# A change to a kernel

A Trainium2 kernel in raw Bass. Each change is traced through the code before it is run; then its result is given, and at the end why.

## The inputs

From the reference program:

~~~python
kernel_name = 'mk_decoder_postln_d4_seqx_r4_c4b520'
~~~

The reference program's inputs, by name, type and shape:

~~~text
x: float32 [8, 256, 256]
ctx_1024: float32 [8, 77, 256]
L0_attn_qkv_w: float32 [256, 768]
L0_attn_qkv_b: float32 [768]
L0_attn_w1_write: float32 [256, 64]
L0_attn_w2_write: float32 [256, 64]
L0_attn_w1_read: float32 [256, 64]
L0_attn_w2_read: float32 [256, 64]
L0_attn_kv_geo_w: float32 [256, 512]
L0_attn_out_w: float32 [256, 256]
L0_attn_out_b: float32 [256]
L0_attn_kv_gate: float32 []
L0_attn_mem_scale: float32 [16]
L0_attn_decay_logits: float32 [16]
L0_xattn_ln1_w: float32 [256]
L0_xattn_ln1_b: float32 [256]
L0_xattn_ln2_w: float32 [256]
L0_xattn_ln2_b: float32 [256]
L0_xattn_Wq: float32 [256, 1024]
L0_xattn_Wkv: float32 [256, 2048]
L0_xattn_Wo: float32 [1024, 256]
L0_ffn_router_w: float32 [256, 8]
L0_ffn_w1: float32 [8, 256, 256]
L0_ffn_w2: float32 [8, 256, 256]
L0_ffn_shared_gate_up: float32 [256, 512]
L0_ffn_shared_down: float32 [256, 256]
L0_ffn_shared_gate_w: float32 [256, 1]
L1_attn_Wq: float32 [256, 256]
L1_attn_bq: float32 [256]
L1_attn_Wk: float32 [256, 256]
L1_attn_bk: float32 [256]
L1_attn_Wv: float32 [256, 256]
L1_attn_bv: float32 [256]
L1_xattn_ln1_g: float32 [256]
L1_xattn_ln1_b: float32 [256]
L1_xattn_ln2_g: float32 [256]
L1_xattn_ln2_b: float32 [256]
L1_xattn_Wq: float32 [256, 1024]
L1_xattn_Wkv: float32 [256, 2048]
L1_xattn_Wo: float32 [1024, 256]
L1_ffn_expert_sel: float32 [16, 256]
L1_ffn_keys: float32 [16, 256, 64]
L1_ffn_values: float32 [16, 64, 256]
L1_ffn_route_scale: float32 [1]
L2_attn_Wq_w: float32 [256, 256]
L2_attn_Wq_b: float32 [256]
L2_attn_Wk_w: float32 [256, 256]
L2_attn_Wk_b: float32 [256]
L2_attn_Wv_w: float32 [256, 256]
L2_attn_Wv_b: float32 [256]
L2_attn_Wo_w: float32 [256, 256]
L2_attn_Wo_b: float32 [256]
L2_xattn_Wq: float32 [256, 256]
L2_xattn_bq: float32 [256]
L2_xattn_Wk: float32 [256, 256]
L2_xattn_bk: float32 [256]
L2_xattn_Wv: float32 [256, 256]
L2_xattn_bv: float32 [256]
L2_xattn_Wp: float32 [256, 256]
L2_xattn_bp: float32 [256]
L2_ffn_rhs: float32 [256, 256]
L3_attn_W_in: float32 [1024, 256]
L3_attn_b_in: float32 [1024]
L3_attn_W_gate: float32 [512, 256]
L3_attn_b_gate: float32 [512]
L3_attn_W_out: float32 [256, 512]
L3_attn_b_out: float32 [256]
L3_attn_A_log: float32 [512, 16]
L3_attn_B_mat: float32 [512, 16]
L3_attn_C_mat: float32 [512, 16]
L3_attn_D_vec: float32 [512]
L3_xattn_Wq: float32 [256, 256]
L3_xattn_bq: float32 [256]
L3_xattn_Wk: float32 [256, 256]
L3_xattn_bk: float32 [256]
L3_xattn_Wv: float32 [256, 256]
L3_xattn_bv: float32 [256]
L3_xattn_Wo: float32 [256, 256]
L3_xattn_bo: float32 [256]
L3_ffn_gate_w: float32 [256, 8]
L3_ffn_w1: float32 [8, 256, 1024]
L3_ffn_w2: float32 [8, 1024, 256]
~~~

## The kernel

This version passes the check below. Parts that the changes do not touch are left out, as marked.

~~~python
from contextlib import ExitStack
import numpy as np
import concourse.bass as bass
from concourse import mybir
F32 = mybir.dt.float32
BF16 = mybir.dt.bfloat16
I32 = mybir.dt.int32
U32 = mybir.dt.uint32
ALU = mybir.AluOpType
ACT = mybir.ActivationFunctionType
AX = mybir.AxisListType
P = 128
# ... lines 13 to 55 left out
PACK = [
# ... lines 57 to 62 left out
    columns([("keys", C * 1024), ("values", 8 * 256), ("sel", C * 16), ("route_scale", 1)]),
# ... lines 64 to 72 left out
SCAN_COLS = sum(n for _, n in SCAN.values())
# ... lines 74 to 77 left out
def tail_dve(nc, S, dve, meanwhile=None):
# ... lines 79 to 82 left out
        last = nc.vector.bn_aggr(S.mv[:, tt, :], S.bst[:, tt, :])
# ... lines 84 to 91 left out
        last = nc.vector.tensor_scalar(S.yn[:, tt, :], S.ysb[:, tt, :], S.mv[:, tt, 0:1], S.rstd[:, tt:tt + 1],
                                       ALU.subtract, ALU.mult)
    last.then_inc(S.yn_ready_pe, 1)
    dve.drain().then_inc(S.yn_ready_pool, 1)
def pool_rstd(nc, S, pool):
    pool.wait_ge(S.ln_stat, 1)
    pool.sem_inc(S.ln_stat, -1)
    nc.gpsimd.tensor_scalar(S.rstd[:], S.mv[:, :, 1], EPS, None, ALU.add)
    pool.drain()
    nc.gpsimd.tensor_tensor(S.rstd[:], S.rstd[:], part(S.const, CONST, "neg_half")[:, 0:TT], ALU.pow)\
        .then_inc(S.ln_rstd, 1)
def tail_pool(nc, S, pool, b):
    pool_rstd(nc, S, pool)
# ... lines 105 to 121 left out
def pool_residual(nc, S, pool, b, bias=None):
# ... lines 123 to 131 left out
def dve_output(nc, S, dve, slot, meanwhile=None):
# ... lines 133 to 140 left out
def sync_x(nc, S, sp, b):
    sp.wait_ge(S.xc_free, 1)
    sp.sem_inc(S.xc_free, -1)
    sp.dma_start(S.xc[:, :, 1:1 + T], S.x_t[:, :, bass.ds(b * T, T)]).then_inc(S.xc_ready, 16)
def prefetch(nc, S, sp, k):
    if k < len(PACK):
        n = sum(w for _, w in PACK[k].values())
        sp.dma_start(S.arena[k % 2][:, 0:n], S.packs[k]).then_inc(S.weights_ready[k], 16)
def pe_units(nc, S, pe, n_units, scores, transposes, product, o_slot, beside, before=()):
    for u in range(n_units + 1):
# ... lines 151 to 165 left out
        if u in beside:
            beside[u]()
# ... lines 168 to 171 left out
def dve_units(nc, S, dve, n_units, row_max, evacuate, normalise, beside):
# ... lines 173 to 176 left out
    for u in range(n_units):
# ... lines 178 to 184 left out
        if u in beside:
            beside[u]()
# ... lines 187 to 191 left out
def act_units(nc, S, act, n_units, exps, evacuate, beside):
    for u in range(n_units):
        if u >= 1:
            act_exps(S, act, exps, u)
        if u in beside:
            beside[u]()
# ... lines 198 to 200 left out
def attention16(nc, S, k, scale, mask=None, cross=False, out=True, geometry=False):
    W, TB = S.arena[k % 2], PACK[k]
    units = [(qt, g) for qt in range(TT) for g in range(H // HU)]
    NU = len(units)
# ... lines 205 to 214 left out
    with ExitStack() as ctx:
# ... lines 216 to 245 left out
        def _(sp):
            def inputs(b):
                sync_x(nc, S, sp, b)
                if cross:
                    sp.dma_start(cc[:], S.ctx_t[:, :, bass.ds(b * CTX, CTX)]).then_inc(S.xc_ready, 16)
# ... lines 251 to 256 left out
        def _(pe):
# ... lines 258 to 272 left out
            def scores(u):
                qt, g = units[u]
                keys = key_range(qt)
                n = len(keys) * kn
                for at, t, m in heads_of(u):
                    h = g * HU + t
                    last = nc.tensor.matmul(S.R[:, u % 2, at], q_t[:, h // HT, qt * P:(qt + 1) * P],
                                            k_own[:, h // HT, h % HT:h % HT + m, keys[0] * kn:keys[0] * kn + n],
# ... lines 281 to 287 left out
            def transposes(u, half):
# ... lines 289 to 294 left out
                if u >= NU - 2 and half == 0:
# ... lines 296 to 302 left out
            def product(u):
                qt, g = units[u]
                keys = key_range(qt)
                if u == NU - 1:
                    pe.sem_inc(S.t_free[0], 1)
                    pe.sem_inc(S.t_free[1], 1)
                for t in range(4):
                    for i, key in enumerate(keys):
                        last = nc.tensor.matmul(S.O[:, o_slot(u), t * VA16:(t + 1) * VA16],
                                                prob_t[0:kn, u % 2, t // 2, i, t % 2, :], v[0:kn, key, g * HU + t, :],
                                                start=(i == 0), stop=(i == len(keys) - 1))
                return last
            def queries():
                if not geometry:
                    pe.wait_ge(S.xc_ready, 32 if cross else 16)
                    pe.sem_inc(S.xc_ready, -(32 if cross else 16))
                pe.wait_ge(S.r_free[0], 1)
                pe.sem_inc(S.r_free[0], -1)
                transposed(S.R[:, 0, :], wq, S.xc[:, :, 1:1 + T]).then_inc(S.q_full, 1)
            def keys(t):
                if t == 0:
                    pe.wait_ge(S.r_free[1], 1)
                    pe.sem_inc(S.r_free[1], -1)
                wk = part(W, TB, "wk", C)
                for c in range(C):
                    last = nc.tensor.matmul(S.R[:, 1, t * BANK:t * BANK + key_tiles * kn], wk[:, c, t * P:(t + 1) * P], src[:, c, :],
                                            start=(c == 0), stop=(c == C - 1))
                last.then_inc(S.k_full if t == 0 else S.k_full_act, 1)
            def values():
                pe.wait_ge(S.t_free[0], 1)
                pe.sem_inc(S.t_free[0], -1)
                wv = part(W, TB, "wv", C)
                for i in range(key_tiles):
                    for c in range(C):
                        last = nc.tensor.matmul(S.T[0:kn, 0, i * D:(i + 1) * D], src[:, c, i * kn:(i + 1) * kn],
                                                wv[:, c, :], start=(c == 0), stop=(c == C - 1))
                last.then_inc(S.v_full, 1)
            def naturals(i):
                tt, slot = i % 4 // 2, i % 2
                if i == 0:
                    pe.wait_ge(S.xc_ready, 16)
                    pe.sem_inc(S.xc_ready, -16)
# ... lines 345 to 360 left out
            def naturals_amid(first, n):
                if first == 0:
                    pe.sem_inc(S.r_free[0], 1)
                    pe.sem_inc(S.r_free[1], 1)
                for i in range(first, first + n):
# ... lines 366 to 380 left out
            def incidences(first):
                if first == 0:
# ... lines 383 to 388 left out
                for u, (qt, g) in list(enumerate(units))[first:first + NU // 2]:
# ... lines 390 to 445 left out
            if geometry:
                beside = {0: lambda: naturals_amid(0, 3), 1: lambda: naturals_amid(3, 3), 2: lambda: naturals_amid(6, 2), NU - 2: queries}
# ... lines 448 to 450 left out
                queries()
                lines_transposed()
                incidences(0)
                incidences(NU // 2)
                gated_keys_transposed()
            else:
                before = {}
                beside = {NU - 2: queries, NU - 1: lambda: keys(0), NU: values}
                queries()
                keys(0)
                values()
                keys(1)
            first_scores()
            with pe.Fori(0, B - 1):
                pe_units(nc, S, pe, NU, scores, transposes, product, o_slot, beside, before)
                if geometry:
                    lines_transposed()
                output(None if geometry else lambda: keys(1))
                if geometry:
                    incidences(0)
                    tail_pe(nc, S, pe, 1)
                    incidences(NU // 2)
# ... lines 473 to 477 left out
            pe_units(nc, S, pe, NU, scores, transposes, product, o_slot, {}, {})
# ... lines 479 to 481 left out
        def _(act):
# ... lines 483 to 516 left out
            def naturals_amid(first, n):
                for i in range(first, first + n):
# ... lines 519 to 527 left out
            def incidences(first):
                for u, (qt, g) in list(enumerate(units))[first:first + NU // 2]:
# ... lines 530 to 547 left out
            def keys():
                act.wait_ge(S.k_full_act, 1)
                act.sem_inc(S.k_full_act, -1)
                act.sem_inc(S.xc_free, 1)
                for h in range(HT):
                    nc.scalar.activation(k_own[:, 1, h, :], S.R[:, 1, BANK:BANK + key_tiles * kn], ACT.Identity,
                                         bias=bk_own[:, h:h + 1], scale=part(S.const, CONST, "head")[:, h:h + 1])
                act.drain().then_inc(S.k_sb, 1)
# ... lines 556 to 561 left out
            if geometry:
# ... lines 563 to 565 left out
                incidences(NU // 2)
                gates()
            else:
                act.wait_ge(S.setup_dve, 1)
                act.sem_inc(S.setup_dve, -1)
                keys()
            act_exps(S, act, exps, 0)
            beside = {}
            if geometry:
                beside = {1: lambda: naturals_amid(0, 3), 2: lambda: naturals_amid(3, 3), 3: lambda: naturals_amid(6, 2)}
            with act.Fori(0, B - 1) as b:
                act_units(nc, S, act, NU, exps, evacuate, beside)
                if geometry:
# ... lines 579 to 582 left out
                    incidences(NU // 2)
                    gates()
                    act_exps(S, act, exps, 0)
                else:
                    attention_transposed()
                    keys()
                    act_exps(S, act, exps, 0)
                    tail_act(nc, S, act, 1, b)
            act_units(nc, S, act, NU, exps, evacuate, {})
# ... lines 592 to 597 left out
        def _(dve):
# ... lines 599 to 631 left out
            def queries():
                dve.wait_ge(S.q_full, 1)
                dve.sem_inc(S.q_full, -1)
                for t in range(C):
                    last = nc.vector.tensor_scalar(q_t[:, t, :], S.R[:, 0, t * T:(t + 1) * T], bq[:, t:t + 1], scale,
                                                   ALU.add, ALU.mult)
                last.then_inc(S.r_free[0], 1)
                if geometry:
                    dve.sem_inc(S.xc_free, 1)
            own = part(S.const, CONST, "head").unsqueeze(2).to_broadcast([P, HT, key_tiles * kn])
            def keys():
                dve.wait_ge(S.k_full, 1)
                dve.sem_inc(S.k_full, -1)
                nc.vector.scalar_tensor_tensor(
                    k_own[:, 0, :, :], S.R[:, 1, 0:key_tiles * kn].unsqueeze(1).to_broadcast([P, HT, key_tiles * kn]),
                    part(W, TB, "bk")[:, 0:1], own, ALU.add, ALU.mult).then_inc(S.r_free[1], 1)
# ... lines 648 to 652 left out
            def values():
                dve.wait_ge(S.v_full, 1)
                dve.sem_inc(S.v_full, -1)
                bv = part(W, TB, "bv").rearrange("p (h d) -> p h d", h=H)
                for i in range(key_tiles):
                    last = nc.vector.tensor_tensor(v[0:kn, i, :, 0:DH16],
                                                   S.T[0:kn, 0, i * D:(i + 1) * D].rearrange("p (h d) -> p h d", h=H),
                                                   bv[0:kn], ALU.add)
                last.then_inc(S.t_free[0], 1)
# ... lines 662 to 745 left out
            if geometry:
                for tt in range(TT):
                    naturals(tt)
                queries()
# ... lines 750 to 754 left out
                beside = {1: lambda: naturals(0), 2: lambda: naturals(1), 3: line_norms, NU - 2: queries, NU - 1: unit_lines}
            else:
                beside = {NU - 2: queries}
                queries()
                nc.vector.tensor_scalar(bk_own[:], part(S.const, CONST, "head"), part(W, TB, "bk")[:, 1:2], None, ALU.mult)\
                    .then_inc(S.setup_dve, 1)
                keys()
                values()
            first_maxima()
            with dve.Fori(0, B - 1):
                dve_units(nc, S, dve, NU, row_max, evacuate, normalise, beside)
# ... lines 766 to 771 left out
                else:
                    values()
                    keys()
                    output(first_maxima)
            dve_units(nc, S, dve, NU, row_max, evacuate, normalise, {})
# ... lines 777 to 797 left out
def perceiver(nc, S, k):
    W, TB = S.arena[k % 2], PACK[k]
    HP = H // 2
    units = [(qt, hp) for qt in range(TT) for hp in range(HP)]
    NU = len(units)
    LATENTS = 4
# ... lines 804 to 807 left out
    with ExitStack() as ctx:
# ... lines 809 to 819 left out
        v = sb("v", [P, 3, H, VA64])
        prob = sb("prob", [P, 2, 2, XK])
        prob_t = sb("prob_t", [P, 2, 2, 3, P])
        neg_max = sb("neg_max", [P, 2, 2])
        rec = sb("rec", [P, 2, 2])
        attn = sb("attn", [P, TT, XI])
        attn_t = sb("attn_t", [P, XI // P, T])
        block = ctx.enter_context(nc.Block())
        @block.sync
        def _(sp):
            for t, n in LC:
                sp.dma_start(ctx_n[0:n, t, :], S.ctx_dram[t * P:t * P + n, :]).then_inc(S.ctx_ready, 16)
            def context(b):
                sp.wait_ge(S.ctx_nt_ready, 1)
                sp.sem_inc(S.ctx_nt_ready, -1)
                sp.dma_start(keys_in[:, :, 0:CTX], ctx_nt[:, :, bass.ds(b * CTX, CTX)]).then_inc(S.xc_ready, 16)
            context(0)
            prefetch(nc, S, sp, k + 1)
            with sp.Fori(1, B) as b:
                context(b)
            sp.wait_ge(S.ctx_nt_ready, 1)
            sp.sem_inc(S.ctx_nt_ready, -1)
        @block.tensor
        def _(pe):
            wq, wkv, wo = part(W, TB, "wq", C), part(W, TB, "wkv", C), part(W, TB, "wo", XI // P)
            pe.wait_ge(S.weights_ready[k], 16)
            def context():
                pe.wait_ge(S.ctx_norm_ready, 1)
                pe.sem_inc(S.ctx_norm_ready, -1)
                for t, n in LC:
                    pe.wait_ge(S.o_free[t % 2], 1)
                    pe.sem_inc(S.o_free[t % 2], -1)
                    for c in range(C):
                        last = nc.tensor.transpose(S.O[:, t % 2, c * P:c * P + n], ctx_n[0:n, t, c * P:(c + 1) * P], S.ident[0:n, 0:n])
                    last.then_inc(S.yt_full, 1)
            def scores(u):
                qt, hp = units[u]
                for i in range(2):
                    last = nc.tensor.matmul(S.R[:, u % 2, i * BANK:i * BANK + XK],
                                            q_t[XD * i:XD * (i + 1), hp, qt * P:(qt + 1) * P],
                                            k_t[XD * i:XD * (i + 1), hp, :], start=True, stop=True)
                return last
            def transposes(u, i):
                if u == 0 and i == 0:
                    pe.wait_ge(S.t_free[0], 1)
                    pe.sem_inc(S.t_free[0], -1)
                    pe.wait_ge(S.t_free[1], 1)
                    pe.sem_inc(S.t_free[1], -1)
                if u >= NU - 2 and i == 0:
                    pe.sem_inc(S.r_free[u % 2], 1)
                for c, n, first in KC:
                    last = nc.tensor.transpose(S.T[0:n, i, c * P:(c + 1) * P], prob[:, u % 2, i, first:first + n], S.ident)
                return last
            def product(u):
                qt, hp = units[u]
                if u == NU - 1:
                    pe.sem_inc(S.t_free[0], 1)
                    pe.sem_inc(S.t_free[1], 1)
                for i in range(2):
                    for c, n, first in KC:
                        last = nc.tensor.matmul(S.O[:, o_slot(u), i * VA64:(i + 1) * VA64], prob_t[0:n, u % 2, i, c, :],
                                                v[0:n, c, 2 * hp + i, :], start=(c == 0), stop=(c == len(KC) - 1))
                return last
            def latents():
                pe.wait_ge(S.lat_ready, 1)
                pe.sem_inc(S.lat_ready, -1)
                for tt in range(TT):
                    pe.wait_ge(S.o_free[tt], 1)
                    pe.sem_inc(S.o_free[tt], -1)
                    for c in range(C):
                        last = nc.tensor.transpose(S.O[:, tt, c * P:(c + 1) * P], lat[:, tt, c * P:(c + 1) * P], S.ident)
                    last.then_inc(S.lt_full, 1)
            def queries(j):
                if j == 0:
                    pe.wait_ge(S.lat_t_ready, 1)
                    pe.sem_inc(S.lat_t_ready, -1)
                pe.wait_ge(S.r_free[j], 1)
                pe.sem_inc(S.r_free[j], -1)
                for i in range(4):
                    for c in range(C):
# ... lines 900 to 909 stand in the diff
                    for i in range(2):
                        for c in range(C):
                            last = nc.tensor.matmul(S.R[:, j % 2, i * BANK:i * BANK + XK], wkv[:, c, (2 * j + i) * P:(2 * j + i + 1) * P],
                                                    keys_in[:, c, :], start=(c == 0), stop=(c == C - 1))
                    last.then_inc(S.k_full, 1)
            def values():
                for kc, n, first in KC:
                    pe.wait_ge(S.r_free[kc % 2], 1)
                    pe.sem_inc(S.r_free[kc % 2], -1)
                    for hv in range(2):
                        for c in range(C):
                            last = nc.tensor.matmul(S.R[0:n, kc % 2, hv * BANK:(hv + 1) * BANK], keys_in[:, c, first:first + n],
                                                    wkv[:, c, XI + hv * BANK:XI + (hv + 1) * BANK], start=(c == 0), stop=(c == C - 1))
                    last.then_inc(S.v_full, 1)
            def attention_transposed():
                pe.wait_ge(S.o_free[0], 1)
                pe.sem_inc(S.o_free[0], -1)
                pe.wait_ge(S.o_free[1], 1)
                pe.sem_inc(S.o_free[1], -1)
                for j in range(4):
                    pe.wait_ge(S.t_free[j % 2], 1)
                    pe.sem_inc(S.t_free[j % 2], -1)
                    for c in range(2):
                        for qt in range(TT):
                            last = nc.tensor.transpose(S.T[:, j % 2, (c * TT + qt) * P:(c * TT + qt + 1) * P],
                                                       attn[:, qt, (2 * j + c) * P:(2 * j + c + 1) * P], S.ident)
                    last.then_inc(S.at_full, 1)
            def output():
                pe.wait_ge(S.t_free[0], 1)
                pe.sem_inc(S.t_free[0], -1)
                pe.wait_ge(S.t_free[1], 1)
                pe.sem_inc(S.t_free[1], -1)
                pe.sem_inc(S.t_free[0], 1)
                pe.sem_inc(S.t_free[1], 1)
                for qt in range(TT):
                    for c in range(XI // P):
                        last = nc.tensor.matmul(S.O[:, 0, qt * D:(qt + 1) * D], attn_t[:, c, qt * P:(qt + 1) * P], wo[:, c, :],
                                                start=(c == 0), stop=(c == XI // P - 1))
                last.then_inc(S.y_full, 1)
            def first_scores():
                pe.wait_ge(S.r_free[0], 1)
                pe.sem_inc(S.r_free[0], -1)
                pe.wait_ge(S.r_free[1], 1)
                pe.sem_inc(S.r_free[1], -1)
                pe.wait_ge(S.k_sb, 1)
# ... lines 955 to 968 stand in the diff
                attention_transposed()
                keys(2)
                output()
                values()
                first_scores()
                tail_pe(nc, S, pe, 1)
            pe_units(nc, S, pe, NU, scores, transposes, product, o_slot, {})
            attention_transposed()
            output()
            tail_pe(nc, S, pe, 1)
        @block.scalar
        def _(act):
            act.wait_ge(S.weights_ready[k], 16)
            def exps(u):
                for i in range(2):
                    last = nc.scalar.activation(prob[:, u % 2, i, :], S.R[:, u % 2, i * BANK:i * BANK + XK], ACT.Exp,
                                                bias=neg_max[:, u % 2, i:i + 1])
                return last
            def evacuate(u):
                nc.scalar.activation(prob_t[:, u % 2, 1, 0:2, :].rearrange("p c q -> p (c q)"), S.T[:, 1, 0:2 * P], ACT.Copy)
                return nc.scalar.activation(prob_t[0:CTX, u % 2, 1, 2, :], S.T[0:CTX, 1, 2 * P:3 * P], ACT.Copy)
            def latents():
                for tt in range(TT):
                    act.wait_ge(S.lt_full, 1)
                    act.sem_inc(S.lt_full, -1)
                    nc.scalar.activation(keys_in[:, :, CTX + tt * P:CTX + (tt + 1) * P],
                                         S.O[:, tt, 0:2 * P].rearrange("p (c t) -> p c t", c=C), ACT.Copy)\
                        .then_inc(S.o_free[tt], 1)
                act.drain().then_inc(S.lat_t_ready, 1)
            def keys(first):
                for j in range(first, first + 2):
                    act.wait_ge(S.k_full, 1)
                    act.sem_inc(S.k_full, -1)
                    nc.scalar.activation(k_t[:, 2 * j:2 * j + 2, :],
                                         S.R[:, j % 2, :].rearrange("p (i n) -> p i n", i=2)[:, :, 0:XK], ACT.Copy)\
                        .then_inc(S.r_free[j % 2], 1)
                if first:
                    act.drain().then_inc(S.k_sb, 1)
            def attention_transposed():
                for j in range(4):
                    act.wait_ge(S.at_full, 1)
                    act.sem_inc(S.at_full, -1)
                    nc.scalar.activation(attn_t[:, 2 * j:2 * j + 2, :], S.T[:, j % 2, :].rearrange("p (c t) -> p c t", c=2),
                                         ACT.Copy).then_inc(S.t_free[j % 2], 1)
            latents()
            for t, n in LC:
                act.wait_ge(S.yt_full, 1)
                act.sem_inc(S.yt_full, -1)
                last = nc.scalar.activation(ctx_nt[:, :, t * P:t * P + n],
                                            S.O[:, t % 2, 0:2 * P].rearrange("p (c t) -> p c t", c=C)[:, :, 0:n], ACT.Copy)
                last.then_inc(S.o_free[t % 2], 1)
            act.drain().then_inc(S.ctx_nt_ready, 1)
            keys(0)
            keys(2)
            act_exps(S, act, exps, 0)
            with act.Fori(0, B - 1) as b:
                act_units(nc, S, act, NU, exps, evacuate, {LATENTS + 3: latents})
                keys(0)
                attention_transposed()
                keys(2)
                act_exps(S, act, exps, 0)
                tail_act(nc, S, act, 1, b)
            act_units(nc, S, act, NU, exps, evacuate, {})
            attention_transposed()
            tail_act(nc, S, act, 1, B - 1)
        @block.vector
        def _(dve):
            dve.wait_ge(S.weights_ready[k], 16)
            nc.vector.memset(v[:, :, :, XD:VA64], 1.0)
            def row_max(u):
                return nc.vector.tensor_reduce(neg_max[:, u % 2, :],
                                               S.R[:, u % 2, :].rearrange("p (i n) -> p i n", i=2)[:, :, 0:XK],
                                               AX.X, ALU.max, negate=True)
            def evacuate(u):
                nc.vector.tensor_copy(prob_t[:, u % 2, 0, 0:2, :].rearrange("p c q -> p (c q)"), S.T[:, 0, 0:2 * P])
                return nc.vector.tensor_copy(prob_t[0:CTX, u % 2, 0, 2, :], S.T[0:CTX, 0, 2 * P:3 * P])
            def normalise(u):
                qt, hp = units[u]
                o = S.O[:, o_slot(u), 0:2 * VA64].rearrange("p (i d) -> p i d", i=2)
                nc.vector.reciprocal(rec[:, u % 2, :], o[:, :, XD])
                dve.drain()
                nc.vector.tensor_tensor(attn[:, qt, hp * P:(hp + 1) * P].rearrange("p (i d) -> p i d", i=2),
                                        o[:, :, 0:XD], rec[:, u % 2, :].unsqueeze(2).to_broadcast([P, 2, XD]), ALU.mult)\
                    .then_inc(S.o_free[o_slot(u)], 1)
            def x_of(b):
                return S.x_nat[:, bass.ds(b * TT, TT), :]
            def latent_statistics(b):
                for tt in range(TT):
                    nc.vector.bn_stats(S.bst[:, tt, :], S.x_nat[:, bass.ds(b * TT + tt, 1), :].rearrange("p a d -> p (a d)"))
                dve.drain()
                for tt in range(TT):
                    last = nc.vector.bn_aggr(S.mv[:, tt, :], S.bst[:, tt, :])
                last.then_inc(S.ln_stat, 1)
            def latents(b):
                dve.wait_ge(S.ln_rstd, 1)
                dve.sem_inc(S.ln_rstd, -1)
                for tt in range(TT):
                    last = nc.vector.tensor_scalar(lat[:, tt, :], S.x_nat[:, bass.ds(b * TT + tt, 1), :].rearrange("p a d -> p (a d)"),
                                                   S.mv[:, tt, 0:1], S.rstd[:, tt:tt + 1], ALU.subtract, ALU.mult)
                for op, name in ((ALU.mult, "lat_w"), (ALU.add, "lat_b")):
                    dve.drain()
                    last = nc.vector.tensor_tensor(lat[:], lat[:], part(W, TB, name).unsqueeze(1).to_broadcast([P, TT, D]), op)
                last.then_inc(S.lat_ready, 1)
            def queries(j):
                dve.wait_ge(S.q_full, 1)
                dve.sem_inc(S.q_full, -1)
                nc.vector.tensor_scalar(q_t[:, 4 * j:4 * j + 4, :].rearrange("p i t -> p (i t)"), S.R[:, j, :],
                                        XD ** -0.5, None, ALU.mult).then_inc(S.r_free[j], 1)
            def values():
                for kc, n, first in KC:
                    dve.wait_ge(S.v_full, 1)
                    dve.sem_inc(S.v_full, -1)
                    nc.vector.tensor_copy(v[0:n, kc, :, 0:XD], S.R[0:n, kc % 2, :].rearrange("p (h d) -> p h d", h=H))\
                        .then_inc(S.r_free[kc % 2], 1)
                dve.sem_inc(S.ctx_nt_ready, 1)
            def output(b, meanwhile=None):
                dve.wait_ge(S.y_full, 1)
                dve.sem_inc(S.y_full, -1)
                nc.vector.tensor_tensor(S.ysb[:], S.O[:, 0, :].rearrange("p (t d) -> p t d", t=TT), x_of(b), ALU.add)\
                    .then_inc(S.o_free[0], 1)
                dve.drain()
                tail_dve(nc, S, dve, meanwhile)
            latent_statistics(0)
            latents(0)
            dve.wait_ge(S.ctx_ready, 16 * len(LC))
            dve.sem_inc(S.ctx_ready, -(16 * len(LC)))
            for t, n in LC:
                nc.vector.bn_stats(cst[0:n, t, :], ctx_n[0:n, t, :])
            nc.vector.memset(cmv[:], 1.0)
            dve.drain()
            for t, n in LC:
                last = nc.vector.bn_aggr(cmv[0:n, t, :], cst[0:n, t, :])
            last.then_inc(S.ctx_stat, 1)
            dve.wait_ge(S.ctx_rstd, 1)
            dve.sem_inc(S.ctx_rstd, -1)
            for t, n in LC:
                nc.vector.tensor_scalar(ctx_n[0:n, t, :], ctx_n[0:n, t, :], cmv[0:n, t, 0:1], crs[0:n, t:t + 1],
                                        ALU.subtract, ALU.mult)
            for op, name in ((ALU.mult, "ctx_w"), (ALU.add, "ctx_b")):
                dve.drain()
                for t, n in LC:
                    last = nc.vector.tensor_tensor(ctx_n[0:n, t, :], ctx_n[0:n, t, :], part(W, TB, name)[0:n, :], op)
            last.then_inc(S.ctx_norm_ready, 1)
            queries(0)
            queries(1)
            values()
            dve_maxima(S, dve, row_max, 0)
            with dve.Fori(0, B - 1) as b:
                dve_units(nc, S, dve, NU, row_max, evacuate, normalise,
                          {LATENTS: lambda: latent_statistics(b + 1), LATENTS + 1: lambda: latents(b + 1),
                           NU - 2: lambda: queries(0), NU - 1: lambda: queries(1)})
                output(b, values)
                dve_maxima(S, dve, row_max, 0)
            dve_units(nc, S, dve, NU, row_max, evacuate, normalise, {})
            output(B - 1)
        @block.gpsimd
        def _(pool):
            pool.wait_ge(S.weights_ready[k], 16)
            pool_rstd(nc, S, pool)
            pool.wait_ge(S.ctx_stat, 1)
            pool.sem_inc(S.ctx_stat, -1)
            nc.gpsimd.tensor_scalar(crs[:], cmv[:, :, 1], EPS, None, ALU.add)
            pool.drain()
            nc.gpsimd.tensor_tensor(crs[:], crs[:], part(S.const, CONST, "neg_half")[:, 0:len(LC)], ALU.pow).then_inc(S.ctx_rstd, 1)
            with pool.Fori(0, B - 1) as b:
                pool_rstd(nc, S, pool)
                tail_pool(nc, S, pool, b)
            tail_pool(nc, S, pool, B - 1)
def pe_logits(nc, S, pe, w, n):
    pe.wait_ge(S.o_free[0], 1)
    pe.sem_inc(S.o_free[0], -1)
    for tt in range(B * TT):
        for c in range(C):
            last = nc.tensor.matmul(S.O[:, 0, tt * 16:tt * 16 + n], S.x_t[:, c, tt * P:(tt + 1) * P], w[:, c, :],
                                    start=(c == 0), stop=(c == C - 1))
    last.then_inc(S.q_full, 1)
def dve_top(nc, S, dve, gate, prob, top, index, index_f, pick, n, experts):
    NT = B * TT
    for tt in range(NT):
        nc.vector.max(top[:, tt, :], prob[:, tt, :])
    dve.drain()
    for tt in range(NT):
        nc.vector.max_index(index[:, tt, :], top[:, tt, :], prob[:, tt, :])
    dve.drain()
    nc.vector.tensor_copy(index_f[:], index[:])
    dve.drain()
    each = [P, NT, experts]
    for j in range(n):
        nc.vector.tensor_tensor(pick[:, :, j, :], part(S.const, CONST, "iota")[:, 0:experts].unsqueeze(1).to_broadcast(each),
                                index_f[:, :, j:j + 1].to_broadcast(each), ALU.is_equal)
    dve.drain()
    for j in range(n):
        nc.vector.tensor_tensor(pick[:, :, j, :], pick[:, :, j, :], prob[:], ALU.mult)
    dve.drain()
    nc.vector.tensor_reduce(gate[:], pick[:].rearrange("p t j e -> p t e j"), AX.X, ALU.add)
    dve.drain()
def x_tile(S, b, tt):
    return S.x_nat[:, bass.ds(b * TT + tt, 1), :].rearrange("p a d -> p (a d)")
def moe_silu(nc, S, k):
    W, TB = S.arena[k % 2], PACK[k]
    E, FC, NT = 8, 2, B * TT
    with ExitStack() as ctx:
        def sb(name, shape, dt=F32):
            return ctx.enter_context(nc.sbuf_tensor(f"{name}_{k}", shape, dt))
        prob = sb("prob", [P, NT, E])
        total = sb("total", [P, NT])
        shared_gate = sb("shared_gate", [P, NT])
        top = sb("top", [P, NT, 8])
        index = sb("index", [P, NT, 8], U32)
        index_f = sb("index_f", [P, NT, 8])
        pick = sb("pick", [P, NT, 2, E])
        gate = sb("gate", [P, NT, E])
        gate_b = sb("gate_b", [P, TT, E])
        shared_b = sb("shared_b", [P, TT])
        hid = sb("hid", [P, 2, FC * T])
        sg = sb("sg", [P, FC * T])
        block = ctx.enter_context(nc.Block())
        @block.sync
        def _(sp):
            prefetch(nc, S, sp, k + 1)
        @block.tensor
        def _(pe):
            w1 = part(W, TB, "w1", E * C)
            w2 = part(W, TB, "w2", E * FC)
            gu, down = part(W, TB, "gate_up", C), part(W, TB, "down", FC)
            pe.wait_ge(S.weights_ready[k], 16)
            def hidden(e, b):
                pe.wait_ge(S.r_free[e % 2], 1)
                pe.sem_inc(S.r_free[e % 2], -1)
                for f in range(FC):
                    for c in range(C):
                        w = w1[:, e * C + c, :] if e < E else gu[:, c, (e - E) * D:(e - E + 1) * D]
                        last = nc.tensor.matmul(S.R[:, e % 2, f * T:(f + 1) * T], w[:, f * P:(f + 1) * P],
                                                S.x_t[:, c, bass.ds(b * T, T)], start=(c == 0), stop=(c == C - 1))
                last.then_inc(S.h_full if e <= E else S.h_full_up, 1)
            def outputs(src, w, slot):
                pe.wait_ge(S.o_free[slot], 1)
                pe.sem_inc(S.o_free[slot], -1)
                for tt in range(TT):
                    for f in range(FC):
                        last = nc.tensor.matmul(S.O[:, slot, tt * D:(tt + 1) * D], src[:, f * T + tt * P:f * T + (tt + 1) * P],
                                                w[:, f, :], start=(f == 0), stop=(f == FC - 1))
                last.then_inc(S.o_full, 1)
            def expert(e):
                pe.wait_ge(S.h_ready, 1)
                pe.sem_inc(S.h_ready, -1)
                outputs(hid[:, e % 2, :], w2[:, e * FC:(e + 1) * FC, :], (e + 1) % 2)
# ... lines 1216 to 1330 left out
def moe_relu(nc, S, k):
    W, TB = S.arena[k % 2], PACK[k]
    E, EH, CHOSEN, NT = 16, 64, 4, B * TT
    HC = E * EH // P
    with ExitStack() as ctx:
# ... lines 1336 to 1355 left out
        def _(pe):
            keys, values = part(W, TB, "keys", C), part(W, TB, "values", HC)
            x = S.xc[:, :, 1:1 + T]
            pe.wait_ge(S.weights_ready[k], 16)
            def hidden():
                pe.wait_ge(S.xc_ready, 16)
                pe.sem_inc(S.xc_ready, -16)
                for tt in range(TT):
                    pe.wait_ge(S.r_free[tt], 1)
                    pe.sem_inc(S.r_free[tt], -1)
                    for at in (0, BANK):
                        for c in range(C):
                            last = nc.tensor.matmul(S.R[:, tt, at:at + BANK], x[:, c, tt * P:(tt + 1) * P], keys[:, c, at:at + BANK],
                                                    start=(c == 0), stop=(c == C - 1))
                    last.then_inc(S.h_full, 1)
            def outputs():
# ... lines 1372 to 1388 left out
                for tt in range(TT):
                    for c in range(HC):
                        last = nc.tensor.matmul(S.O[:, 0, tt * D:(tt + 1) * D], hid_t[:, c, tt * P:(tt + 1) * P], values[:, c, :],
# ... lines 1392 to 1466 left out
def int8_product(nc, S, k):
    W, TB = S.arena[k % 2], PACK[k]
# ... lines 1469 to 1586 left out
def selective_scan(nc, S, k):
    W, TB = S.arena[k % 2], PACK[k]
# ... lines 1589 to 1592 left out
    with ExitStack() as ctx:
# ... lines 1594 to 1607 left out
        def _(sp):
# ... lines 1609 to 1624 left out
            with sp.Fori(0, B) as b:
                sp.wait_ge(S.xc_free, 1)
                sp.sem_inc(S.xc_free, -1)
                sp.dma_start(gc[:], gated[:, :, bass.ds(b * T, T)]).then_inc(S.xc_ready, 16)
            sp.wait_ge(S.xc_free, 1)
        @block.tensor
        def _(pe):
# ... lines 1632 to 1659 left out
            with pe.Fori(0, B) as b:
                pe.wait_ge(S.xc_ready, 16)
                pe.sem_inc(S.xc_ready, -16)
# ... lines 1663 to 1761 left out
def moe_capacity(nc, S, k, out):
    W, TB = S.arena[k % 2], PACK[k]
# ... lines 1764 to 1788 left out
        to = sb("to", [P, NT], U32)
# ... lines 1790 to 2074 left out
def decoder(nc, dram, layers=range(12)):
    with ExitStack() as ctx:
        S = Shared()
# ... lines 2078 to 2083 left out
        S.s_full = sem("s_full")
        S.max_ready = sem("max_ready")
        S.p_ready = sem("p_ready")
        S.t_full = sem("t_full")
        S.t_full_act = sem("t_full_act")
        S.pt_ready = sem("pt_ready")
        S.o_full = sem("o_full")
        S.q_full = sem("q_full")
        S.k_full = sem("k_full")
        S.k_full_act = sem("k_full_act")
        S.v_full = sem("v_full")
        S.v_full_act = sem("v_full_act")
        S.h_full = sem("h_full")
        S.h_full_up = sem("h_full_up")
        S.y_full = sem("y_full")
        S.at_full = sem("at_full")
        S.yt_full = sem("yt_full")
        S.ln_stat = sem("ln_stat")
        S.ln_rstd = sem("ln_rstd")
        S.yn_ready_pe = sem("yn_ready_pe")
        S.yn_ready_pool = sem("yn_ready_pool")
        S.yn_free = sem("yn_free")
        S.x_ready = sem("x_ready")
        S.xres_ready = sem("xres_ready")
        S.xres_free = sem("xres_free")
        S.xc_ready = sem("xc_ready")
        S.xc_free = sem("xc_free")
        S.setup_act = sem("setup_act")
        S.setup_dve = sem("setup_dve")
        S.nat_full = sem("nat_full")
        S.nat_full_act = sem("nat_full_act")
        S.line_ready = sem("line_ready")
        S.lt_full = sem("lt_full")
        S.inc_full = sem("inc_full")
        S.k_nat_ready = sem("k_nat_ready")
        S.lr_full = sem("lr_full")
        S.lines_sb = sem("lines_sb")
        S.inc_free = sem("inc_free")
        S.inc_ready = sem("inc_ready")
        S.mem_ready = sem("mem_ready")
        S.gate_exp = sem("gate_exp")
        S.norm_sum = sem("norm_sum")
        S.norm_root = sem("norm_root")
        S.ctx_ready = sem("ctx_ready")
        S.ctx_stat = sem("ctx_stat")
        S.ctx_rstd = sem("ctx_rstd")
        S.ctx_norm_ready = sem("ctx_norm_ready")
        S.ctx_nt_ready = sem("ctx_nt_ready")
        S.lat_ready = sem("lat_ready")
        S.lat_t_ready = sem("lat_t_ready")
        S.k_sb = sem("k_sb")
        S.hid_free = sem("hid_free")
        S.h_ready = sem("h_ready")
        S.sg_ready = sem("sg_ready")
        S.sh_ready = sem("sh_ready")
        S.scan_w = sem("scan_w")
        S.scan_w_pe = sem("scan_w_pe")
        S.scan_w_act = sem("scan_w_act")
        S.scan_w_pool = sem("scan_w_pool")
        S.scan_w_free = sem("scan_w_free")
        S.diag_ready = sem("diag_ready")
        S.state_ready = sem("state_ready")
        S.state_used = sem("state_used")
        S.xp_ready = sem("xp_ready")
        S.decay_ready = sem("decay_ready")
        S.decay_free = sem("decay_free")
        S.zeros_ready = sem("zeros_ready")
        S.slots_clear = sem("slots_clear")
        S.to_ready = sem("to_ready")
        S.to_free = sem("to_free")
        S.scattered = sem("scattered")
        S.dispatched = sem("dispatched")
        S.combined = sem("combined")
        S.gathered = sems("gathered", 4)
        S.ye_free = sem("ye_free")
        S.ye_ready = sem("ye_ready")
        S.out_stored = sem("out_stored")
        S.r_free = sems("r_free")
        S.t_free = sems("t_free")
        S.o_free = sems("o_free")
        S.ew_ready = sems("ew_ready")
        S.ew_free = sems("ew_free")
        S.xe_ready = sems("xe_ready")
        S.xe_free = sems("xe_free")
        S.ye_stored = sems("ye_stored")
        S.weights_ready = sems("weights_ready", len(PACK))
        loaded = ctx.enter_context(nc.semaphore("loaded"))
        set_up = ctx.enter_context(nc.semaphore("set_up"))
        S.x_nat = sb("x_nat", [P, B * TT, D])
        S.x_t = sb("x_t", [P, C, N])
        S.ctx_t = sb("ctx_t", [P, C, B * CTX])
        S.const = sb("const", [P, sum(n for _, n in CONST.values())])
        S.masks = sb("masks", [P, 2, P], BF16)
        ident_b = sb("ident_b", [P, P], BF16)
        S.arena = [sb(f"arena{i}", [P, W_COLS]) for i in range(2)]
        S.xc = sb("xc", [P, C, 1 + T])
        S.xres = sb("xres", [P, TT, D])
        S.ysb = sb("ysb", [P, TT, D])
        S.yn = sb("yn", [P, TT, D])
        S.bst = sb("bst", [P, TT, 6])
        S.mv = sb("mv", [P, TT, 2])
        S.rstd = sb("rstd", [P, TT])
        S.ident = part(S.const, CONST, "ident")
        S.ident_b = ident_b[:]
        S.R = ctx.enter_context(nc.psum_tensor("R", [P, 2, 2 * BANK], F32))
        S.T = ctx.enter_context(nc.psum_tensor("T", [P, 2, BANK], F32))
        S.O = ctx.enter_context(nc.psum_tensor("O", [P, 2, BANK], F32))
        S.packs = [dram[f"pack{i}"] for i in range(len(PACK))]
        S.ctx_dram, S.scan_dram, S.w1_dram, S.w2_dram = dram["ctx"], dram["scan"], dram["w1"], dram["w2"]
        S.xe_dram = nc.dram_tensor("slots_in", (E3 * CAP + N, D), F32, kind="Internal").ap()
        S.ye_dram = nc.dram_tensor("slots_out", (E3 * CAP + 1, D), F32, kind="Internal").ap()
# ... lines 2195 to 2318 left out
~~~

## The check

Each version is built for the chip and then run in the instruction-level simulator with its race detector on. The run must end, and the outputs must be finite and agree with the reference within bounds. A version can fail by a data race, a semaphore race, a deadlock, NaN or inf, wrong values, a read of memory that it has not written, or a refusal by the build. The simulator fills memory that was never written with NaN and refuses most reads of bytes that still belong to an earlier tile. The race detector takes semaphore waits and drains, with what follows from them, as order. Queue order serves between TensorE's matmuls and transposes, except in the row-tile case below; on another engine it does not order a compute instruction's write after an earlier compute instruction's read, whatever the distance. It also counts as data races, when nothing orders them, two engines on one PSUM bank and 32-partition quadrant, reads included; two matmuls from different row tiles of one tiling mode into one bank and quadrant; and two Pool instructions in which different Q7 cores both read or both write the same 16 partitions, the cores being counted from each operand's start partition. A wait on an engine's compute instruction covers its earlier compute instructions. Most reads of SBUF or PSUM bytes last written under another tensor's name are refused, padding included.

## Change 1, to the kernel above

~~~diff
--- before.py
+++ after.py
@@ -900,10 +900,10 @@
                         last = nc.tensor.matmul(S.R[:, j, i * T:(i + 1) * T], wq[:, c, (4 * j + i) * P:(4 * j + i + 1) * P],
                                                 keys_in[:, c, CTX:XK], start=(c == 0), stop=(c == C - 1))
                 last.then_inc(S.q_full, 1)
+            def context_columns():
+                pe.wait_ge(S.xc_ready, 16)
+                pe.sem_inc(S.xc_ready, -16)
             def keys(first):
-                if first == 0:
-                    pe.wait_ge(S.xc_ready, 16)
-                    pe.sem_inc(S.xc_ready, -16)
                 for j in range(first, first + 2):
                     pe.wait_ge(S.r_free[j % 2], 1)
                     pe.sem_inc(S.r_free[j % 2], -1)
@@ -955,14 +955,15 @@
                 pe.sem_inc(S.k_sb, -1)
                 scores(0).then_inc(S.s_full, 1)
                 scores(1).then_inc(S.s_full, 1)
-            beside = {LATENTS + 2: latents, NU - 2: lambda: queries(0), NU - 1: lambda: queries(1), NU: lambda: keys(0)}
+            beside = {LATENTS + 2: latents, NU - 2: lambda: queries(0), NU - 1: lambda: queries(1), NU: lambda: (context_columns(), keys(0))}
             latents()
             queries(0)
             queries(1)
             context()
+            context_columns()
+            values()
             keys(0)
             keys(2)
-            values()
             first_scores()
             with pe.Fori(0, B - 1):
                 pe_units(nc, S, pe, NU, scores, transposes, product, o_slot, beside)
~~~

### Trace

1. The hunks, in order.
   - Hunk 1 takes the `xc_ready` wait and decrement out of `keys(first)` and puts it in a new PE function, `context_columns()`.
   - Hunk 2a makes the entry `NU` of `beside` run `context_columns()` and then `keys(0)`.
   - Hunk 2b changes the PE prologue from `keys(0)`, `keys(2)`, `values()` to `context_columns()`, `values()`, `keys(0)`, `keys(2)`. This touches `keys_in`, `k_t`, `v`, both slots of `S.R`, and the semaphores `r_free`, `k_full`, `v_full`, `xc_ready` and `ctx_nt_ready`.

2. Does every reader of the context columns still follow the `xc_ready` wait? In the prologue `context_columns()` comes directly before `values()`, and `keys` follows on the same PE queue. In the loop the lambda's tuple evaluates `context_columns()` first and `keys(0)` second, the same instruction order as before. The latent columns `CTX:XK` are covered by `lat_t_ready`, waited on in `queries(0)`. The moved wait loses nothing.

3. Do the `r_free` counts still balance in the prologue? `queries(0)` takes slot 0 and `queries(1)` slot 1; DVE `queries` returns each.
   - `values()` runs kc = 0, 1, 2 on slots 0, 1, 0. DVE returns each with `.then_inc(S.r_free[kc % 2], 1)`, so the kc = 2 wait needs the return of kc = 0.
   - `keys(0)` takes slot 0 (returned after kc = 2) and slot 1 (returned after kc = 1). ACT returns both, `keys(2)` takes both, and ACT returns both.
   - `first_scores()` takes both again.
   Each count goes between 0 and 1, and each wait has one possible source at that point.

4. Can the new order deadlock? DVE runs `queries(0)`, `queries(1)`, `values()`, then the maxima. Its `values()` needs only `v_full`, which PE now raises earlier. ACT runs `latents()`, the context transposes, `keys(0)` and `keys(2)`; it waits on `k_full`, which PE raises after the values. Neither engine waits on the other here except through PE in the new order. `k_sb` comes from ACT's drain after j = 3. No cycle appears.

5. Who may overwrite `keys_in[:, :, 0:CTX]`, and when? The sync engine's `context(b)` does: `sp.wait_ge(S.ctx_nt_ready, 1)`, the decrement, then `sp.dma_start(keys_in[:, :, 0:CTX], ...)`. The first token comes from ACT's `act.drain().then_inc(S.ctx_nt_ready, 1)` and is used by `context(0)`. The later tokens come from DVE, at the end of `values()`: `dve.sem_inc(S.ctx_nt_ready, 1)`.

6. That token's meaning before the change: DVE's last `v_full` wait covers PE's last values matmul and PE's earlier instructions. With `keys(0)` and `keys(2)` earlier on PE, the token meant that all readers of `keys_in` for batch 0 had finished.

7. The prologue after the change, by hand. PE raises `v_full` for kc = 0, 1, 2. DVE copies three times and increments `ctx_nt_ready`. On sync, `context(0)` is done and `prefetch` carries no printed wait, so `with sp.Fori(1, B) as b:` at b = 1 takes the token and starts the DMA into `keys_in[:, :, 0:CTX]`. Meanwhile PE runs `keys(0)` and `keys(2)`, whose matmuls read `keys_in[:, c, :]`, all XK columns, context included.

8. Does any other wait hold that DMA behind the keys? Sync waits on nothing else between the two contexts. `xc_ready` is signalled by the DMA, not waited on by sync. The release of slot 0 at kc = 2 lets `keys(0)` start around the moment the token is raised; `keys(2)` must also wait for ACT's evacuations. Nothing links `k_full` or `k_sb` to `ctx_nt_ready`. The write of batch 1 and the reads of batch 0 are therefore unordered. The Trainium skill describes DMA and engines as independent parties that only semaphores order. The loops run to `B - 1`, and `context(b + 1)` data is consumed there, so b = 1 exists for any B of at least 2.

9. Loop trips: `keys(0)` at `NU`, `attention_transposed()`, `keys(2)`, `output()`, `values()`. Values are still last, so the token remains sound there. The fault lies in the prologue alone.

10. Is `ctx_nt_ready` itself raced? DVE's increment follows PE's `xc_ready` wait, which follows sync's first decrement. That order holds. `xc_ready` is decremented by PE before `v_full`, hence before the b = 1 DMA adds 16.

11. Weighing: the missing order is certain on every schedule, and the detector should report the DMA write against the key matmuls' reads. Wrong values in `k_t` would be only a possible later symptom. The forecast is a data race on `keys_in`.

Verdict before the run: it fails with a data race (chance of passing: 4 in 100).

### Result

The version failed with a data race.

~~~text
RaceCondition: Single-core race (core 0)
READ(keys_in_1) without proper synchronization with prior op WRITE(keys_in_1) that updates xc_ready to 16, but this READ only waited on xc_ready >= 0 since its last clear or decrement (144 increments before that are not counted). The prior op is SDMA packets on HWDGE queue of SP (qSPDynamicHW) engines 0,1,2,3,4,5,6,7,8,9,10,11,12,13,14,15 (#21 on engine 0).
Prior Instruction I-1677 :  SP DMACopy out=[dt.float32@keys_in_1_set:[[666, 128], [333, 2], [1, 77]]] in=[dt.float32@ctx_nt_1_set:R[SP_tmp_1675][[1232, 128], [616, 2], [1, 77]]] queue=qSPDynamicHW mode=Copy oob_is_err=True cce_op=AluOpType.bypass single_packet=False ant_dge_precooked=False  update:S[xc_ready]+=16
Current Instruction I-1761 :  PE Matmult out=[dt.float32@R_set:[[2048, 128], [1, 333]]] in=[dt.float32@keys_in_1_set:[[666, 128], [1, 333]], dt.float32@arena1_set+2048:[[9984, 128], [1, 128]]] start_tensor_calc=True stop_tensor_calc=False tile_size=(128, 128) tile_position=(0, 0) 
~~~

## Trying a fix

Steps 7 and 8 found it: I-1677 is the SP copy into 77 columns of `keys_in_1`, I-1761 a key matmul reading all 333. The token must follow keys and values alike. `first_scores()` fits: its `k_sb` and `r_free` waits cover both, in prologue and loop.

~~~diff
--- before.py
+++ after.py
@@ -956,4 +956,5 @@
                 scores(0).then_inc(S.s_full, 1)
                 scores(1).then_inc(S.s_full, 1)
+                pe.sem_inc(S.ctx_nt_ready, 1)
             beside = {LATENTS + 2: latents, NU - 2: lambda: queries(0), NU - 1: lambda: queries(1), NU: lambda: (context_columns(), keys(0))}
             latents()
@@ -1082,5 +1083,4 @@
                     nc.vector.tensor_copy(v[0:n, kc, :, 0:XD], S.R[0:n, kc % 2, :].rearrange("p (h d) -> p h d", h=H))\
                         .then_inc(S.r_free[kc % 2], 1)
-                dve.sem_inc(S.ctx_nt_ready, 1)
             def output(b, meanwhile=None):
                 dve.wait_ge(S.y_full, 1)
~~~

In the prologue `k_sb` puts the token after the key matmuls, and in the loop `r_free` puts it after the values. `first_scores()` runs B times, as DVE `values()` did, so sync still finds B + 1 tokens with the one from ACT. Each PE increment follows `context_columns()`, hence sync's previous decrement. The later token could delay a copy, but no wait before it needs that copy. A second hidden fault is the remaining, small risk. Chance of passing: 93 in 100.

The patched version passed the check.

The pass confirms the cause: with the token raised by PE in `first_scores()`, the race is gone, and `values()` still precedes the keys. It does not show the result on a chip, where the patched version was not run. The patch cures the fault, but `k_sb` also waits for ACT's evacuations, which the copy does not need. A prologue token from ACT after `keys(2)`, in place of DVE's there, could keep DVE's token in the loop (not run).

## Why change 1 failed

A token that frees a buffer vouches only for the reads that come no later than the instruction it rests on. Before the change PE's program order protected these lines: the keys stood ahead of the last values matmul, and a wait on an engine's compute instruction covers its earlier compute instructions. The rule comes from the code's semaphores and from the Trainium skill's overview, by which engines run in parallel and synchronize only through semaphores. A chip could be harmed too: batch 0's keys could take batch 1's context columns (not run).

The trace in hindsight. The forecast was right. Steps 6 to 8 decided it, and they hold. Step 3's balance takes the starting `r_free` counts from left-out lines. The fix's claim that `r_free` covers the values in the loop rests on the same counts, and on the left-out parts of the unit loops. The printed shapes settle the B that step 8 left open: 616 / 77 = 8 batches, so a second context copy exists. The message reports the pair as a read after the DMA's write, the same unordered accesses that step 11 named.

To carry over. When reads of a shared buffer are reordered on one engine, find the token that frees the buffer and check that the instruction it rests on is still the last reader or is ordered after it, in the prologue as well as in the loop.
